# A change to a kernel

A Trainium2 kernel in raw Bass. Each change is traced through the code before it is run; then its result is given, and at the end why.

## The inputs

From the reference program:

~~~python
kernel_name = 'mk_cond_resid_d4_seqx_r2_4bebe5'
~~~

The reference program's inputs, by name, type and shape:

~~~text
x: float32 [32, 128, 2048]
cond_128: float32 [32, 128]
fside_S_0: float32 [128]
L0_cond_W0: float32 [128, 128]
L0_cond_b0: float32 [128]
L0_cond_W1: float32 [128, 128]
L0_cond_b1: float32 [128]
L0_cond_W2: float32 [128, 8]
L0_cond_b2: float32 [8]
L0_cond_weight: float32 [8, 128, 128, 1]
L0_cond_bias_k: float32 [8, 128]
L1_cond_weight: float32 [128, 32, 9]
L1_cond_c_weight: float32 [128, 128]
L2_cond_W0: float32 [128, 128]
L2_cond_b0: float32 [128]
L2_cond_W1: float32 [128, 128]
L2_cond_b1: float32 [128]
L2_cond_W2: float32 [128, 8]
L2_cond_b2: float32 [8]
L2_cond_weight: float32 [8, 128, 128, 1]
L2_cond_bias_k: float32 [8, 128]
L3_cond_W0: float32 [128, 128]
L3_cond_b0: float32 [128]
L3_cond_W1: float32 [128, 128]
L3_cond_b1: float32 [128]
L3_cond_W2: float32 [128, 8]
L3_cond_b2: float32 [8]
L3_cond_weight: float32 [8, 128, 128, 1]
L3_cond_bias_k: float32 [8, 128]
~~~

## The kernel

This version passes the check below. Parts that the changes do not touch are left out, as marked.

~~~python
import itertools
from contextlib import ExitStack
import concourse.bass as bass
from concourse import mybir
F32 = mybir.dt.float32
F32R = mybir.dt.float32r
ALU = mybir.AluOpType
ACT = mybir.ActivationFunctionType
AX_X = mybir.AxisListType.X
P = 128
B = 32
L = 2048
K = 8
PH = 4
G = 4
CG = P // G
T = L // PH
TAPS = 9
SHIFTS = 3
TAPMATS = SHIFTS * PH
# ... lines 21 to 31 stand in the diff
HALVES = 2
PER = PH // HALVES
YBUFS = 4
CONV_A = 18
LAG = 2
LAST_WAIT = 5
N_COND, N_B0, N_B1, N_W0 = 0, B, B + NL, B + 2 * NL
N_W1 = N_W0 + NL * P
N_W2 = N_W1 + NL * P
N_B2 = N_W2 + NL * K
# ... lines 42 to 49 stand in the diff
    if value > 0:
        eng.wait_ge(semaphore, value)
def cond_resid_kernel(nc, x, net, consts, mix, bias, conv, c_weight, w3, out):
    with ExitStack() as ctx:
        def sb(name, shape, dt=F32):
            return ctx.enter_context(nc.sbuf_tensor(name, shape, dt))
        def sem(name):
            return ctx.enter_context(nc.semaphore(name))
        def two(name, shape, dt=F32):
            return [sb(f"{name}{j}", shape, dt) for j in range(2)]
        x_sb = two("x_sb", [P, G, T])
        x_hi = two("x_hi", [P, PER, T], F32R)
        x_lo = two("x_lo", [P, PER, T], F32R)
        x1_hi = two("x1_hi", [P, PH, T + 2], F32R)
        x1_lo = two("x1_lo", [P, PH, T + 2], F32R)
        x2_hi = two("x2_hi", [P, G, T], F32R)
        x2_lo = two("x2_lo", [P, G, T], F32R)
        y_all = sb("y_all", [P, YBUFS, PER, T])
        a0_hi = two("a0_hi", [P, G, P], F32R)
        a0_lo = two("a0_lo", [P, G, P], F32R)
        m_hi = two("m_hi", [P, G, P], F32R)
        m_lo = two("m_lo", [P, G, P], F32R)
        a0_rep = sb("a0_rep", [P, 2, G, PAIR, P])
        m_rep = sb("m_rep", [P, 2, G, PAIR, P])
        a0_all = sb("a0_all", [P, B, P])
        m_all = sb("m_all", [P, B, P])
        conv_hi = sb("conv_hi", [P, TAPMATS, P], F32R)
        conv_lo = sb("conv_lo", [P, TAPMATS, P], F32R)
# ... lines 78 to 87 stand in the diff
        conv_f = sb("conv_f", [P, TAPMATS, P])
        cw_sb = sb("cw_sb", [P, P])
        d_sb = sb("d_sb", [P, B])
        bias_sb = sb("bias_sb", [K, NL, P])
        att3_diag = sb("att3_diag", [K, K, B])
        ones_k = sb("ones_k", [K, P])
        idle_sb = sb("idle_sb", [P, 2 * P], F32R)
        hid0 = sb("hid0", [P, NL, B])
        hid1 = sb("hid1", [P, NL, B])
        lmax = sb("lmax", [NB, 1])
        lsub = sb("lsub", [NB, K])
# ... lines 99 to 124 stand in the diff
        w1_sb = net_sb[:, N_W1:N_W1 + NL * P].rearrange("p (n m) -> p n m", n=NL)
        w2_sb = net_sb[:, N_W2:N_W2 + NL * K].rearrange("p (n k) -> p n k", n=NL)
        b2_sb, ones_sb = net_sb[0:NL, N_B2:N_B2 + K], net_sb[0:NL, N_ONES:N_ONES + NB]
        b0_sb, b1_sb = net_sb[:, N_B0:N_B0 + NL], net_sb[:, N_B1:N_B1 + NL]
        def banks(name, n):
            return ctx.enter_context(nc.psum_tensor(name, [P, n, T], F32))
# ... lines 131 to 137 stand in the diff
        bias_loaded = sem("bias_loaded")
        c_weight_loaded = sem("c_weight_loaded")
        d_ready = sem("d_ready")
        d_saved = sem("d_saved")
        d_loaded = sem("d_loaded")
        conv_loaded = sem("conv_loaded")
        e_loaded = sem("e_loaded")
        x_loaded = [sem(f"x_loaded{j}") for j in range(2)]
        x_first = [sem(f"x_first{j}") for j in range(2)]
# ... lines 147 to 151 left out
        chain = sem("chain")
        pool_chain = sem("pool_chain")
        h_made = [sem(f"h{n}_made") for n in range(2)]
        gelus = [sem(f"gelus{n}") for n in range(2)]
        logits_made = sem("logits_made")
        logits_less_max = sem("logits_less_max")
# ... lines 158 to 172 stand in the diff
        mix_out_a = sem("mix_out_a")
        c_made = sem("c_made")
        bias_out = sem("bias_out")
        c2_att_ready = sem("c2_att_ready")
        e_made = sem("e_made")
        e_out = sem("e_out")
        m_made = sem("m_made")
        m_out = sem("m_out")
# ... lines 181 to 184 left out
        x_hi_done = sem("x_hi_done")
        x_lo_done = sem("x_lo_done")
        l0_done = sem("l0_done")
        x1_hi_done = sem("x1_hi_done")
        x1_lo_done = sem("x1_lo_done")
        conv_done = sem("conv_done")
        x2_hi_done = sem("x2_hi_done")
        x2_lo_done = sem("x2_lo_done")
        y_done = sem("y_done")
        y_out = sem("y_out")
# ... lines 195 to 218 stand in the diff
            def load_half(n, h):
                sp.dma_start(x_sb[n % 2][:, PER * h:PER * (h + 1)],
                             x[n, :, PER * h:PER * (h + 1), :]).then_inc(x_first[h], DMA)
            def load(n):
                wait(sp, x_lo_done, HALVES * (n - 1))
                sp.dma_start(x_sb[n % 2][:], x[n]).then_inc(x_loaded[n % 2], DMA)
            def save(src, scratch, first, last, saved):
                sp.dma_start(scratch[first:last].rearrange("q p x -> p q x"),
                             src[:, PAIR * first:PAIR * last, :].rearrange("p (q n) m -> p q (n m)",
                                                                           n=PAIR)).then_inc(saved, DMA)
            def replicate(scratch, dst, loaded, pair, phases):
                for p in phases:
                    sp.dma_start(dst[rows(p), pair % 2].rearrange("c g n m -> c g (n m)"),
                                 scratch[pair].rearrange("(g c) x -> c g x", g=G)).then_inc(loaded[pair % 2], DMA)
            def replicate_a0(pair, phases):
                if pair < B // PAIR:
                    sp.wait_ge(a0_saved[min(pair, 1)], DMA)
                    wait(sp, a0_split, 2 * PAIR * (pair - 1))
                    replicate(a0_dram, a0_rep, a0_rep_loaded, pair, phases)
            def replicate_m(pair, phases):
                if pair < B // PAIR:
                    sp.wait_ge(m_saved[min(PAIR * pair // QUAD, 1)], DMA)
                    wait(sp, m_split, 2 * PAIR * (pair - 1))
                    replicate(m_dram, m_rep, m_rep_loaded, pair, phases)
            def store_last(p):
                k = HALVES * (B - 1) + p // PER
                if p % 2 == 0:
                    sp.wait_ge(y_out, PH * (B - 1) + p // 2 + 1)
                else:
                    sp.wait_ge(last_out, p // 2 + 1)
                sp.dma_start(out[B - 1, :, p, :], y_all[:, k % YBUFS, p % PER]).then_inc(stored[k % YBUFS], DMA)
            def store(n, h):
# ... lines 251 to 258 stand in the diff
            sp.dma_start(cw_sb[:], c_weight).then_inc(c_weight_loaded, DMA)
            for n in range(1, NL):
                sp.dma_start(mix_f[n], mix[:, n]).then_inc(mix_loaded[n], DMA)
# ... lines 262 to 281 stand in the diff
            sp.wait_ge(e_made, 1)
            sp.wait_ge(bias_out, 1)
            replicate_m(0, range(PH))
            load(3)
            sp.wait_ge(m_out, B // QUAD)
            save(m_all, m_dram, QUAD // PAIR, B // PAIR, m_saved[1])
            for n in range(B):
                part = range(PER * (n % 2), PER * (n % 2 + 1))
# ... lines 290 to 295 left out
                    store(n - 1, 1)
            for p in range(PH):
                store_last(p)
            for j in range(YBUFS):
                parts = HALVES * B // YBUFS + (j in [(HALVES * (B - 1) + h) % YBUFS for h in range(HALVES)])
                sp.wait_ge(stored[j], DMA * parts)
# ... lines 302 to 308 stand in the diff
                pe.matmul(h_ps[layer][n], w, a, start=True, stop=True).then_inc(h_made[layer], 1)
            def logits():
                pe.matmul(logits_ps[0:NB], ones_sb, b2_sb, start=True, stop=False, skip_group_check=True)
                for n in range(NL):
                    pe.wait_ge(gelus[1], n + 1)
                    mm = pe.matmul(logits_ps[rows(n)], hid1[:, n, :], w2_sb[:, n, :], start=False, stop=True,
                                   skip_group_check=True)
                mm.then_inc(logits_made, 1)
# ... lines 317 to 323 stand in the diff
                          stop=True).then_inc(att_t_made, 1)
            def fill(n):
                for _ in range(n):
                    pe.matmul(prep_ps[1][:, 0:2 * P], idle_sb[:, 0:P], idle_sb[:], start=True, stop=True)
# ... lines 328 to 357 stand in the diff
                pe.wait_ge(bias_loaded, DMA)
                pe.wait_ge(ones_set, 1)
                pe.wait_ge(att3_diag_ready, 1)
                pe.wait_ge(d_ready, 1)
                pe.matmul(c0_ps, bias_sb[:, 0, :], att_t[:, 0, :], start=True, stop=True)
                pe.matmul(att3_ps.rearrange("p k n -> p (k n)"), ones_k[:], att3_diag[:].rearrange("j k n -> j (k n)"),
                          start=True, stop=True)
                pe.matmul(c2_ps, bias_sb[:, 1, :], att_t[:, 1, :], start=True, stop=True).then_inc(c_made, 1)
            def bias_e(options):
                if 0 in options:
                    pe.wait_ge(e_loaded, DMA)
                    pe.wait_ge(c2_att_ready, 1)
                    for n in range(1, NL):
                        pe.matmul(e_ps, bias_sb[:, n, :], att_t[:, n, :], start=(n == 1), stop=False)
                for k in options:
                    mm = pe.matmul(e_ps, w3_sb[:, k, :], c2_att[:, k, :], start=False, stop=(k == K - 1))
# ... lines 374 to 392 stand in the diff
                            mm.then_inc(l0_done, 1)
                        yield
            def conv_steps(n, g):
                if n == 0 and g == 0:
# ... lines 397 to 403 stand in the diff
                for j in range(TAPMATS):
                    s, q = j // PH, j % PH
                    for w, a in ((conv_hi, x1_hi), (conv_lo, x1_hi), (conv_hi, x1_lo)):
                        mm = pe.matmul(cv_ps[:, g, :], w[rows(g), j, :], a[n % 2][rows(g), q, s:s + T],
                                       start=(i == 0), stop=(i == steps - 1))
                        i += 1
                        if i == steps:
                            mm.then_inc(conv_done, 1)
                        yield
            def out_bank(n, p):
                return (cv_ps if n == B - 1 else aux_ps)[:, p, :]
            def out_steps(n, p):
                pe.wait_ge(m_split, 2 * (n + 1))
                pe.wait_ge(x2_lo_done, PH * (n + 1))
                if n + 2 < B:
                    pe.wait_ge(x1_lo_done, PH * (n + 2) + p + 1)
                elif n + 2 == B:
                    pe.wait_ge(y_out, PH * (n - 1) + p + 1)
                i, steps = 0, 3 * G
                for g in range(G):
                    for w, a in ((m_hi, x2_hi), (m_lo, x2_hi), (m_hi, x2_lo)):
                        mm = pe.matmul(out_bank(n, p), w[n % 2][rows(p), g, :], a[n % 2][rows(p), g, :],
                                       start=(i == 0), stop=(i == steps - 1))
                        i += 1
                        if i == steps:
                            mm.then_inc(y_done, 1)
# ... lines 430 to 441 left out
                yield from conv_steps(B - 1, g)
                yield from out_steps(B - 2, g)
                for _ in range(LAST_WAIT - LAG * g):
                    yield
                yield from out_steps(B - 1, g)
            def in_turn(quads):
# ... lines 448 to 473 stand in the diff
            def gelu(layer, n):
# ... lines 475 to 498 stand in the diff
                    nc.scalar.activation(x1_hi[n % 2][:, p, 1:T + 1], aux_ps[:, p, :], ACT.Identity,
                                         bias=c0_all[:, n:n + 1]).then_inc(x1_hi_done, 1)
            def x2_out(n):
                if n == 0:
                    act.wait_ge(d_loaded, PH * DMA)
                for g in range(G):
                    act.wait_ge(conv_done, PH * n + g + 1)
                    nc.scalar.activation(x2_hi[n % 2][:, g, :], cv_ps[:, g, :], ACT.Identity,
                                         bias=d_all[:, g, n:n + 1]).then_inc(x2_hi_done, 1)
            def evacuate_y(n, phases=range(PH)):
                for p in phases:
                    k = HALVES * n + p // PER
                    if p % PER == 0:
                        wait(act, stored[k % YBUFS], DMA * (k // YBUFS))
                    act.wait_ge(y_done, PH * n + p + 1)
                    bank = cv_ps if n == B - 1 else aux_ps
                    nc.scalar.activation(y_all[:, k % YBUFS, p % PER, :], bank[:, p, :], ACT.Identity,
                                         bias=e_all[:, n:n + 1]).then_inc(y_out, 1)
# ... lines 517 to 538 stand in the diff
                    x2_out(n - 1)
                if n + 1 < B:
                    x1_out(n + 1)
                if n == 1:
                    act.wait_ge(e_out, 1)
                if 0 < n < B - 2:
# ... lines 545 to 548 left out
            evacuate_y(B - 1, range(0, PH, 2))
        @block.gpsimd
        def _(pool):
            nc.gpsimd.memset(ones_k[:], 1.0).then_inc(ones_set, 1)
            for j in range(2):
                for buf in (x1_hi[j], x1_lo[j]):
# ... lines 555 to 568 stand in the diff
                pool.wait_ge(a0_rep_loaded[pair % 2], DMA * PH * (pair // 2 + 1))
                wait(pool, l0_done, PH * (n - 1))
                nc.gpsimd.tensor_copy(a0_hi[n % 2][:], src).then_inc(a0_split, 1)
                pool.wait_ge(a0_split, 2 * n + 1)
                nc.gpsimd.tensor_tensor(a0_lo[n % 2][:], src, a0_hi[n % 2][:].bitcast(F32),
                                        ALU.subtract).then_inc(a0_split, 1)
            def split_m(n):
                pair = n // PAIR
                src = m_rep[:, pair % 2, :, n % PAIR, :]
                pool.wait_ge(m_rep_loaded[pair % 2], DMA * PH * (pair // 2 + 1))
                wait(pool, y_done, PH * (n - 1))
                nc.gpsimd.tensor_copy(m_hi[n % 2][:], src).then_inc(m_split, 1)
                pool.wait_ge(m_split, 2 * n + 1)
# ... lines 582 to 604 stand in the diff
                split_m(n)
        @block.vector
        def _(dve):
            steps = [0]
            def after(ins):
# ... lines 610 to 627 stand in the diff
                split_x_lo(n, h)
            def x1_out(n):
                for p in range(PH):
                    dve.wait_ge(x1_hi_done, PH * n + p + 1)
                    nc.vector.scalar_tensor_tensor(x1_lo[n % 2][:, p, 1:T + 1], aux_ps[:, p, :], c0_all[:, n:n + 1],
                                                   x1_hi[n % 2][:, p, 1:T + 1].bitcast(F32), ALU.add,
                                                   ALU.subtract).then_inc(x1_lo_done, 1)
            def x2_out(n):
                if n == 0:
                    dve.wait_ge(d_loaded, PH * DMA)
                for g in range(G):
                    dve.wait_ge(x2_hi_done, PH * n + g + 1)
# ... lines 640 to 703 stand in the diff
                k = HALVES * (B - 1) + p // PER
                dve.wait_ge(stored[k % YBUFS], DMA * (k // YBUFS))
                dve.wait_ge(y_done, PH * (B - 1) + p + 1)
                nc.vector.tensor_scalar(y_all[:, k % YBUFS, p % PER, :], cv_ps[:, p, :], e_all[:, B - 1:B], None,
                                        ALU.add).then_inc(last_out, 1)
_INS = ["x", "net", "consts", "mix", "bias", "conv", "c_weight", "w3"]
def kernel(**inputs):
    import numpy as np
    import concourse.bacc as bacc
    from concourse.bass_utils import run_bass_kernel_spmd
    a = {n: np.asarray(v) for n, v in inputs.items()}
    layers = ("L0", "L2", "L3")
    def stack(name, axis):
        return np.stack([a[f"{n}_cond_{name}"] for n in layers], axis=axis)
    taps = a["L1_cond_weight"].reshape(G, CG, CG, TAPS)
    conv = np.zeros((G, CG, SHIFTS, PH, PH, CG), np.float32)
    for s in range(SHIFTS):
        for q in range(PH):
            for p in range(PH):
                k = PH * (s - 1) + q - p + TAPS // 2
# ... lines 724 to 730 stand in the diff
        "net": np.concatenate([a["cond_128"].T, stack("b0", 1), stack("b1", 1), stack("W0", 1).reshape(P, NL * P),
                               stack("W1", 1).reshape(P, NL * P), stack("W2", 1).reshape(P, NL * K),
# ... lines 733 to 740 stand in the diff
        "bias": stack("bias_k", 1).reshape(K, NL * P),
        "w3": w[2].transpose(2, 0, 1).reshape(P, K * P),
        "conv": conv.reshape(P, TAPMATS, P),
        "c_weight": a["L1_cond_c_weight"].T,
    }
    nc = bacc.Bacc("TRN2", target_bir_lowering=False, num_devices=1)
    arrays, args = {}, []
    for name in _INS:
        v = np.ascontiguousarray(laid[name])
        arrays[f"in_{name}_dram"] = v
        args.append(nc.dram_tensor(f"in_{name}_dram", v.shape, mybir.dt.from_np(v.dtype), kind="ExternalInput").ap())
    args.append(nc.dram_tensor("out_dram", (B, P, PH, T), F32, kind="ExternalOutput").ap())
    cond_resid_kernel(nc, *args)
    got = run_bass_kernel_spmd(nc, [arrays], core_ids=[0]).results[0]["out_dram"]
    return np.ascontiguousarray(got.transpose(0, 1, 3, 2)).reshape(B, P, L)
~~~

## The check

Each version is built for the chip and then run in the instruction-level simulator with its race detector on. The run must end, and the outputs must be finite and agree with the reference within bounds. A version can fail by a data race, a semaphore race, a deadlock, NaN or inf, wrong values, a read of memory that it has not written, or a refusal by the build. The simulator fills memory that was never written with NaN and refuses most reads of bytes that still belong to an earlier tile. The race detector takes semaphore waits and drains, with what follows from them, as order. Queue order serves between TensorE's matmuls and transposes, except in the row-tile case below; on another engine it does not order a compute instruction's write after an earlier compute instruction's read, whatever the distance. It also counts as data races, when nothing orders them, two engines on one PSUM bank and 32-partition quadrant, reads included; two matmuls from different row tiles of one tiling mode into one bank and quadrant; and two Pool instructions in which different Q7 cores both read or both write the same 16 partitions, the cores being counted from each operand's start partition. A wait on an engine's compute instruction covers its earlier compute instructions. Most reads of SBUF or PSUM bytes last written under another tensor's name are refused, padding included.

## Change 1, to the kernel above

~~~diff
--- before.py
+++ after.py
@@ -21,11 +21,11 @@
 NL = 3
 OG = 16
 NOG = P // OG
-HO = OG // 2
-HALF_ROWS = P // 2
-ROUND = 2
-ROUNDS = NOG // ROUND
-MIXES = NL * ROUNDS
+HO = OG // G
+LANES = 4
+MIXES = NL * NOG
+BY_SCALAR = [t % 2 == 0 or t == 9 for t in range(MIXES)]
+DIAGONAL = OG * (LANES - 1) + HO
 DMA = 16
 PAIR = 2
 QUAD = 4
@@ -42,8 +42,6 @@
 N_ONES = N_B2 + K
 NB = NL * B
 NET_COLS = N_ONES + NB
-def half_rows(h):
-    return slice(HALF_ROWS * h, HALF_ROWS * (h + 1))
 def rows(g):
     return slice(CG * g, CG * (g + 1))
 def wait(eng, semaphore, value):
@@ -78,10 +76,11 @@
         c0_all = sb("c0_all", [P, B])
         d_all = sb("d_all", [P, G, B])
         e_all = sb("e_all", [P, B])
-        consts_sb = sb("consts_sb", [P, P + OG + HO + 1 + CG])
-        eye_sb, diagonal_sb = consts_sb[:, 0:P], consts_sb[:, P:P + OG]
-        mask_sb = consts_sb[:, P + OG:P + OG + HO]
-        fside_sb, eye32_sb = consts_sb[:, P + OG + HO:P + OG + HO + 1], consts_sb[:, P + OG + HO + 1:]
+        consts_sb = sb("consts_sb", [P, P + DIAGONAL + HO + 1 + CG])
+        eye_sb, diagonal_sb = consts_sb[:, 0:P], consts_sb[:, P:P + DIAGONAL]
+        mask_sb = consts_sb[:, P + DIAGONAL:P + DIAGONAL + HO]
+        fside_sb = consts_sb[:, P + DIAGONAL + HO:P + DIAGONAL + HO + 1]
+        eye32_sb = consts_sb[:, P + DIAGONAL + HO + 1:]
         a0_dram = nc.dram_tensor("a0_pairs", [B // PAIR, P, PAIR * P], F32).ap()
         d_dram = nc.dram_tensor("d_rows", [P, B], F32).ap()
         m_dram = nc.dram_tensor("m_pairs", [B // PAIR, P, PAIR * P], F32).ap()
@@ -99,26 +98,26 @@
         lexp = sb("lexp", [NB, K])
         lsum = sb("lsum", [NB, 1])
         linv = sb("linv", [NB, 1])
-        shares = sb("shares", [NB, 2, K, HO])
-        att_hi = sb("att_hi", [P, NL, B], F32R)
+        shares = sb("shares", [NB, LANES, K, HO])
+        spread = sb("spread", [P, NL, B, HO])
         att_t = sb("att_t", [K, NL, B])
         c2_sb = sb("c2_sb", [P, B])
         c2_att = sb("c2_att", [P, K, B])
-        def by_og(flat, at):
-            return flat[:, at:at + NOG * P].rearrange("p (g m) -> p g m", g=NOG)
         m_flat = m_all[:].rearrange("p n m -> p (n m)")
-        mix_f = [by_og(m_flat, NOG * P * n) for n in range(NL)]
-        mix_diagonal = [m_flat[:, NOG * P * n:NOG * P * n + NOG * (P + OG)].rearrange(
-            "p (g m) -> p g m", g=NOG)[:, :, 0:OG] for n in range(NL)]
+        mix_f, mix_diagonal = [], []
+        for flat in (m_flat[:, 0:2 * NOG * P], m_flat[:, 2 * NOG * P:], a0_rep[:].rearrange("p s g k m -> p (s g k m)")):
+            at = flat.shape[1] - NOG * P
+            mix_f.append(flat[:, at:].rearrange("p (g m) -> p g m", g=NOG))
+            mix_diagonal.append([flat[:, first - skip:first - skip + G * (P + HO)].rearrange(
+                "p (j m) -> p j m", j=G)[:, :, skip:skip + DIAGONAL]
+                for first, skip in ((at, 0), (at + G * P + LANES * OG, P + HO - DIAGONAL))])
         rep_flat = m_rep[:].rearrange("p s g k m -> p (s g k m)")
         net_sb = rep_flat[:, 0:NET_COLS]
         w3_sb = rep_flat[:, K * P:2 * K * P].rearrange("p (k m) -> p k m", k=K)
-        x2_flat = [[b[:].rearrange("p g t -> p (g t)") for b in pair] for pair in (x2_hi, x2_lo)]
-        mix_parts = [[by_og(x2_flat[half][n // 2], NOG * P * (n % 2)) for half in range(2)] for n in range(NL)]
-        def by_batch(flat, at):
-            return flat[:, at:at + B * HO].rearrange("p (b o) -> p b o", b=B)
-        spread = [[by_batch(b[:].rearrange("p j m -> p (j m)"), 0) for b in (conv_hi, conv_lo)]]
-        spread += [[by_batch(x2_flat[half][1], NOG * P + B * HO * n) for half in range(2)] for n in range(NL - 1)]
+        def x_parts(n, h):
+            if n == 1:
+                return x2_hi[1][:, PER * h:PER * (h + 1)], x2_lo[1][:, PER * h:PER * (h + 1)]
+            return x_hi[h][:], x_lo[h][:]
         a23_all = [y_all[:].rearrange("p s q t -> p (s q t)").rearrange("p (n m) -> p n m", n=B), m_all]
         cond_sb = net_sb[:, N_COND:N_COND + B]
         w0_sb = net_sb[:, N_W0:N_W0 + NL * P].rearrange("p (n m) -> p n m", n=NL)
@@ -131,7 +130,6 @@
         cv_ps = banks("cv_ps", G)
         aux_ps = banks("aux_ps", G)
         net_loaded = sem("net_loaded")
-        net1_loaded = sem("net1_loaded")
         net2_loaded = sem("net2_loaded")
         consts_loaded = sem("consts_loaded")
         mix_loaded = [sem(f"mix_loaded{n}") for n in range(NL)]
@@ -158,15 +156,12 @@
         exp_done = sem("exp_done")
         shares_ready = sem("shares_ready")
         att_made = sem("att_made")
-        att_split = sem("att_split")
         ones_set = sem("ones_set")
         idle_set = sem("idle_set")
         att3_diag_ready = sem("att3_diag_ready")
         att_t_made = sem("att_t_made")
         att_t_ready = sem("att_t_ready")
-        spread_hi = [sem(f"spread_hi{n}") for n in range(NL)]
-        spread_lo = [sem(f"spread_lo{n}") for n in range(NL)]
-        mix_split = [sem(f"mix_split{n}") for n in range(NL)]
+        spread_ready = sem("spread_ready")
         mix_made = sem("mix_made")
         mix_eyed = [sem(f"mix_eyed{n}") for n in range(NL)]
         mix_out_v = sem("mix_out_v")
@@ -195,24 +190,22 @@
         last_out = sem("last_out")
         prep_ps = [cv_ps[:, 2, :], cv_ps[:, 3, :], cv_ps[:, 0, :], cv_ps[:, 1, :]]
         RING = len(prep_ps)
-        MIX_RING = 3
-        def mix_bank(n, half):
-            return (*prep_ps, aux_ps[:, 2, :], aux_ps[:, 3, :])[2 * (n % MIX_RING) + half]
-        def mix_columns(n, half):
-            layer, j = n // ROUNDS, ROUND * OG * (n % ROUNDS)
+        mix_ps = [*prep_ps, aux_ps[:, 2, :], aux_ps[:, 3, :], aux_ps[:, 0, :]]
+        MIX_RING = len(mix_ps)
+        def mix_bank(t):
+            return mix_ps[t % MIX_RING].rearrange("p (j b o) -> p b j o", j=G, b=B)
+        def mix_columns(t):
+            layer, u = t // NOG, t % NOG
             to = a0_all if layer == 0 else a23_all[layer - 1]
-            return to[:, :, j:j + ROUND * OG].rearrange("p b (g h o) -> p h g b o", g=ROUND, h=2)[:, half]
+            return to[:, :, OG * u:OG * (u + 1)].rearrange("p b (j o) -> p b j o", j=G)
+        def mix_taken(t):
+            return mix_out_a if BY_SCALAR[t] else mix_out_v, sum(by == BY_SCALAR[t] for by in BY_SCALAR[:t + 1])
         h_ps = [[cv_ps[:, h, 0:B]] + [aux_ps[:, 2 * h + n, 0:B] for n in range(NL - 1)] for h in range(2)]
         logits_ps = cv_ps[:, 2, 0:K]
-        d_ps = aux_ps[:, 1, 128:128 + B]
-        c2_ps = aux_ps[:, 1, 256 + B:256 + 2 * B]
-        att3_ps = aux_ps[:, 0, 256:256 + K * B].rearrange("p (k n) -> p k n", k=K)
-        c0_ps = aux_ps[:, 1, 256:256 + B]
         att_ps = aux_ps[:, 0, 0:NB].rearrange("p (n b) -> p n b", b=B)
-        att_lo_ps = aux_ps[:, 0, 128:128 + NB].rearrange("p (n b) -> p n b", b=B)
         att_t_ps = aux_ps[0:K, 1, 0:NB].rearrange("k (n b) -> k n b", b=B)
-        QUAD_RING = RING - 1
-        e_ps = prep_ps[QUAD_RING][:, 0:B]
+        c0_ps, d_ps, c2_ps, e_ps = (aux_ps[:, 1, P + B * i:P + B * (i + 1)] for i in range(4))
+        att3_ps = aux_ps[:, 1, 2 * P:2 * P + K * B].rearrange("p (k n) -> p k n", k=K)
         block = ctx.enter_context(nc.Block())
         @block.sync
         def _(sp):
@@ -251,8 +244,7 @@
                 k = HALVES * n + h
                 sp.wait_ge(y_out, PH * n + PER * (h + 1))
                 sp.dma_start(out[n, :, PER * h:PER * (h + 1), :], y_all[:, k % YBUFS]).then_inc(stored[k % YBUFS], DMA)
-            sp.dma_start(net_sb[:, :N_W0 + P], net[:, :N_W0 + P]).then_inc(net_loaded, DMA)
-            sp.dma_start(net_sb[:, N_W0 + P:N_W1], net[:, N_W0 + P:N_W1]).then_inc(net1_loaded, DMA)
+            sp.dma_start(net_sb[:, :N_W1], net[:, :N_W1]).then_inc(net_loaded, DMA)
             sp.dma_start(net_sb[:, N_W1:], net[:, N_W1:]).then_inc(net2_loaded, DMA)
             sp.dma_start(mix_f[0], mix[:, 0]).then_inc(mix_loaded[0], DMA)
             sp.dma_start(consts_sb[:], consts).then_inc(consts_loaded, DMA)
@@ -262,20 +254,21 @@
             sp.dma_start(bias_sb[:], bias.rearrange("k (n m) -> k n m", n=NL)).then_inc(bias_loaded, DMA)
             load_half(0, 0)
             load_half(0, 1)
+            sp.dma_start(w3_sb, w3.rearrange("p (k m) -> p k m", k=K)).then_inc(e_loaded, DMA)
             sp.dma_start(conv_f[:], conv).then_inc(conv_loaded, DMA)
-            sp.dma_start(w3_sb, w3.rearrange("p (k m) -> p k m", k=K)).then_inc(e_loaded, DMA)
-            sp.wait_ge(mix_out_v, ROUNDS)
-            sp.wait_ge(mix_out_a, ROUNDS)
+            sp.wait_ge(d_ready, 1)
+            sp.dma_start(d_dram, d_sb[:]).then_inc(d_saved, DMA)
+            sp.wait_ge(*mix_taken(NOG - 2))
+            sp.wait_ge(*mix_taken(NOG - 1))
             save(a0_all, a0_dram, 0, 1, a0_saved[0])
             replicate_a0(0, range(PH))
             load(1)
-            sp.wait_ge(d_ready, 1)
-            sp.dma_start(d_dram, d_sb[:]).then_inc(d_saved, DMA)
             save(a0_all, a0_dram, 1, B // PAIR, a0_saved[1])
             load(2)
             sp.wait_ge(d_saved, DMA)
             for p in range(PH):
                 sp.dma_start(d_all[rows(p)], d_dram.rearrange("(g c) b -> c g b", g=G)).then_inc(d_loaded, DMA)
+            sp.wait_ge(mix_made, MIXES)
             replicate_a0(1, range(PH))
             sp.wait_ge(m_out, 1)
             save(m_all, m_dram, 0, QUAD // PAIR, m_saved[0])
@@ -302,7 +295,7 @@
         @block.tensor
         def _(pe):
             def hidden(layer, n):
-                pe.wait_ge(net2_loaded if layer else net1_loaded if n else net_loaded, DMA)
+                pe.wait_ge(net2_loaded if layer else net_loaded, DMA)
                 if layer:
                     pe.wait_ge(gelus[0], n + 1)
                 w, a = (w1_sb[:, n, :], hid0[:, n, :]) if layer else (w0_sb[:, n, :], cond_sb)
@@ -317,7 +310,7 @@
             def attention():
                 pe.wait_ge(consts_loaded, DMA)
                 pe.wait_ge(shares_ready, 1)
-                pe.matmul(att_ps.rearrange("p n b -> p (n b)"), shares[:].rearrange("q h k o -> q (h k o)"),
+                pe.matmul(att_ps.rearrange("p n b -> p (n b)"), shares[:].rearrange("q c k o -> q (c k o)"),
                           eye_sb[0:NB, 0:NB], start=True, stop=True).then_inc(att_made, 1)
                 bias_d()
                 pe.matmul(att_t_ps.rearrange("k n b -> k (n b)"), shares[:, 0, :, 0], eye_sb[0:NB, 0:NB], start=True,
@@ -328,30 +321,29 @@
             def bias_d():
                 pe.wait_ge(c_weight_loaded, DMA)
                 pe.matmul(d_ps, cw_sb[:], cond_sb, start=True, stop=True)
-            def mixture(n):
-                layer, j = n // ROUNDS, n % ROUNDS
-                wait(pe, mix_out_v, n + 1 - MIX_RING)
-                wait(pe, mix_out_a, n + 1 - MIX_RING)
-                (w_hi, w_lo), (a_hi, a_lo) = mix_parts[layer], spread[layer]
-                for k, (w, a) in enumerate(((w_hi, a_hi), (w_lo, a_hi), (w_hi, a_lo))):
-                    if j == 0:
-                        pe.wait_ge(mix_split[layer], min(k, 1) + 1)
-                        pe.wait_ge((spread_hi, spread_lo)[k // 2][layer], 1)
-                    for i in range(ROUND):
-                        for h in range(2):
-                            mm = pe.matmul(mix_bank(n, h)[:, B * HO * i:B * HO * (i + 1)],
-                                           w[half_rows(h), ROUND * j + i, :],
-                                           a[half_rows(h)].rearrange("p b o -> p (b o)"), start=(k == 0 and i == 0),
-                                           stop=(k == 2), skip_group_check=True)
-                mm.then_inc(mix_made, 1)
+            def mixtures(first):
+                layer, h = first // NOG, first % NOG // LANES
+                pe.wait_ge(mix_eyed[layer], 2)
+                pe.wait_ge(spread_ready, layer + 1)
+                for j in range(G):
+                    for c in range(LANES):
+                        t = first + c
+                        if j == 0 and MIX_RING <= t:
+                            pe.wait_ge(*mix_taken(t - MIX_RING))
+                        elif j == 0 and t == MIX_RING - 1:
+                            pe.wait_ge(spread_ready, NL)
+                        mm = pe.matmul(mix_ps[t % MIX_RING][:, P * j:P * (j + 1)], mix_f[layer][rows(c), G * h + j, :],
+                                       spread[rows(c), layer].rearrange("p b o -> p (b o)"), start=True, stop=True)
+                        if j == G - 1:
+                            mm.then_inc(mix_made, 1)
             def quad_product(m):
                 if m == 0:
-                    pe.wait_ge(mix_out_v, MIXES)
-                    pe.wait_ge(mix_out_a, MIXES)
-                wait(pe, m_out, m + 1 - QUAD_RING)
+                    pe.wait_ge(*mix_taken(MIXES - 2))
+                    pe.wait_ge(*mix_taken(MIXES - 1))
+                wait(pe, m_out, m + 1 - RING)
                 for k in range(QUAD):
                     n = QUAD * m + k
-                    mm = pe.matmul(prep_ps[m % QUAD_RING][:, P * k:P * (k + 1)], a23_all[0][:, n, :],
+                    mm = pe.matmul(prep_ps[m % RING][:, P * k:P * (k + 1)], a23_all[0][:, n, :],
                                    a23_all[1][:, n, :], start=True, stop=True)
                 mm.then_inc(m_made, 1)
             def biases():
@@ -374,19 +366,19 @@
                 return mm
             def layer0_steps(n, p):
                 if n == 0 and p == 0:
-                    pe.wait_ge(spread_lo[NL - 1], 1)
-                    pe.wait_ge(att_t_ready, 1)
-                    pe.wait_ge(c2_att_ready, 1)
-                    pe.wait_ge(bias_out, 1)
+                    pe.wait_ge(e_out, 1)
                 pe.wait_ge(a0_split, 2 * (n + 1))
                 wait(pe, y_out, PH * (n - 3) + p + 1)
+                if n in (1, 2):
+                    pe.wait_ge(x1_lo_done, PH * (n - 1) + p + 1)
                 i, steps = 0, 3 * G
                 for g in range(G):
                     h = g // PER
                     if g % PER == 0:
                         pe.wait_ge(x_lo_done, HALVES * n + h + 1)
-                    for w, a in ((a0_hi, x_hi), (a0_lo, x_hi), (a0_hi, x_lo)):
-                        mm = pe.matmul(aux_ps[:, p, :], w[n % 2][rows(p), g, :], a[h][rows(p), g % PER, :],
+                    hi, lo = x_parts(n, h)
+                    for w, a in ((a0_hi, hi), (a0_lo, hi), (a0_hi, lo)):
+                        mm = pe.matmul(aux_ps[:, p, :], w[n % 2][rows(p), g, :], a[rows(p), g % PER, :],
                                        start=(i == 0), stop=(i == steps - 1))
                         i += 1
                         if i == steps:
@@ -397,7 +389,6 @@
                     pe.wait_ge(conv_split, 2)
                     pe.wait_ge(zero_cols, 4)
                     pe.wait_ge(m_out, B // QUAD)
-                    pe.wait_ge(e_out, 1)
                 pe.wait_ge(x1_lo_done, PH * (n + 1))
                 wait(pe, x2_lo_done, PH * (n - 1) + g + 1)
                 i, steps = 0, 3 * TAPMATS
@@ -448,26 +439,28 @@
                 while sum([next(q, True) is None for q in quads]):
                     pass
             pe.wait_ge(idle_set, 1)
-            fill(8)
+            fill(7)
             for n in range(NL):
                 hidden(0, n)
             for n in range(NL):
                 hidden(1, n)
             logits()
-            fill(7)
+            fill(8)
             attention()
-            for n in range(MIXES):
-                mixture(n)
+            mixtures(0)
+            mixtures(LANES)
             biases()
+            mixtures(2 * LANES)
+            mixtures(3 * LANES)
+            mixtures(4 * LANES)
+            bias_e(range(0, 4))
+            mixtures(5 * LANES)
+            bias_e(range(4, K)).then_inc(e_made, 1)
             for m in range(4):
                 quad_product(m)
-            bias_e(range(0, 4))
             in_turn([layer0_steps(0, p) for p in range(PH)])
-            quad_product(4)
-            quad_product(5)
-            bias_e(range(4, K)).then_inc(e_made, 1)
-            quad_product(6)
-            quad_product(7)
+            for m in range(4, B // QUAD):
+                quad_product(m)
             in_turn([lane(g) for g in range(G)])
         @block.scalar
         def _(act):
@@ -475,24 +468,19 @@
                 bias, to = ((b0_sb, hid0), (b1_sb, hid1))[layer]
                 act.wait_ge(h_made[layer], n + 1)
                 nc.scalar.activation(to[:, n, :], h_ps[layer][n], ACT.Gelu, bias=bias[:, n:n + 1]).then_inc(gelus[layer], 1)
-            def mix_evacuate(n):
-                act.wait_ge(mix_made, n + 1)
-                nc.scalar.activation(mix_columns(n, 1),
-                                     mix_bank(n, 1).rearrange("p (g b o) -> p g b o", g=ROUND, b=B),
-                                     ACT.Identity).then_inc(mix_out_a, 1)
+            def mix_evacuate(t):
+                act.wait_ge(mix_made, t + 1)
+                nc.scalar.activation(mix_columns(t), mix_bank(t), ACT.Identity).then_inc(mix_out_a, 1)
             for layer in range(2):
                 for n in range(NL):
                     gelu(layer, n)
             act.wait_ge(logits_less_max, 1)
             nc.scalar.activation(lexp[:], lsub[:], ACT.Exp, accum_out=lsum[:]).then_inc(exp_done, 1)
-            def split_x_hi(n, h):
-                act.wait_ge((x_loaded[1] if n else x_first[h]), DMA)
-                wait(act, l0_done, PH * n)
-                wait(act, x_hi_done, (HALVES * n + h) * n)
-                nc.scalar.activation(x_hi[h][:], x_sb[n][:, PER * h:PER * (h + 1)], ACT.Identity).then_inc(x_hi_done, 1)
-            def split_mix_hi(n):
-                act.wait_ge(mix_eyed[n], 1)
-                nc.scalar.activation(mix_parts[n][0], mix_f[n], ACT.Identity).then_inc(mix_split[n], 1)
+            def split_second_x_hi(h):
+                act.wait_ge(x_loaded[1], DMA)
+                act.wait_ge(x_hi_done, HALVES + h)
+                nc.scalar.activation(x_parts(1, h)[0], x_sb[1][:, PER * h:PER * (h + 1)],
+                                     ACT.Identity).then_inc(x_hi_done, 1)
             def x1_out(n, phases=range(PH)):
                 for p in phases:
                     act.wait_ge(l0_done, PH * n + p + 1)
@@ -517,22 +505,19 @@
             def m_evacuate(m):
                 act.wait_ge(m_made, m + 1)
                 nc.scalar.activation(m_all[:, QUAD * m:QUAD * (m + 1), :].rearrange("p n m -> p (n m)"),
-                                     prep_ps[m % QUAD_RING], ACT.Identity).then_inc(m_out, 1)
-            split_mix_hi(1)
-            split_mix_hi(2)
-            for n in range(MIXES):
-                mix_evacuate(n)
-            split_x_hi(0, 0)
-            split_x_hi(0, 1)
-            for m in range(4):
-                m_evacuate(m)
+                                     prep_ps[m % RING], ACT.Identity).then_inc(m_out, 1)
+            for t in range(MIXES):
+                if BY_SCALAR[t]:
+                    mix_evacuate(t)
+            m_evacuate(0)
+            split_second_x_hi(0)
+            m_evacuate(1)
+            split_second_x_hi(1)
+            m_evacuate(2)
+            m_evacuate(3)
             act.wait_ge(bias_out, 1)
-            x1_out(0, range(0, PER))
-            m_evacuate(4)
-            x1_out(0, range(PER, PH))
-            m_evacuate(5)
-            split_x_hi(1, 1)
-            for m in range(6, B // QUAD):
+            x1_out(0)
+            for m in range(4, B // QUAD):
                 m_evacuate(m)
             for n in range(B):
                 if 0 < n:
@@ -555,14 +540,15 @@
                     nc.gpsimd.memset(buf[:, :, 0:T + 2:T + 1].bitcast(F32), 0.0).then_inc(zero_cols, 1)
             def add_identity(n):
                 pool.wait_ge(mix_loaded[n], DMA)
-                nc.gpsimd.tensor_tensor(mix_diagonal[n], mix_diagonal[n],
-                                        diagonal_sb.unsqueeze(1).to_broadcast([P, NOG, OG]),
-                                        ALU.add).then_inc(mix_eyed[n], 1)
-            def split_mix_lo(n):
-                pool.wait_ge(mix_eyed[n], 1)
-                pool.wait_ge(mix_split[n], 1)
-                nc.gpsimd.tensor_tensor(mix_parts[n][1], mix_f[n], mix_parts[n][0].bitcast(F32),
-                                        ALU.subtract).then_inc(mix_split[n], 1)
+                for diagonal in mix_diagonal[n]:
+                    nc.gpsimd.tensor_tensor(diagonal, diagonal, diagonal_sb.unsqueeze(1).to_broadcast([P, G, DIAGONAL]),
+                                            ALU.add).then_inc(mix_eyed[n], 1)
+            def split_first_x(h):
+                pool.wait_ge(x_first[h], DMA)
+                src, (hi, lo) = x_sb[0][:, PER * h:PER * (h + 1)], x_parts(0, h)
+                nc.gpsimd.tensor_copy(hi, src).then_inc(x_hi_done, 1)
+                pool.wait_ge(x_hi_done, h + 1)
+                nc.gpsimd.tensor_tensor(lo, src, hi.bitcast(F32), ALU.subtract).then_inc(x_lo_done, 1)
             def split_a0(n):
                 pair = n // PAIR
                 src = a0_rep[:, pair % 2, :, n % PAIR, :]
@@ -582,23 +568,21 @@
                 nc.gpsimd.tensor_tensor(m_lo[n % 2][:], src, m_hi[n % 2][:].bitcast(F32),
                                         ALU.subtract).then_inc(m_split, 1)
             pool.wait_ge(consts_loaded, DMA)
-            add_identity(0)
-            split_mix_lo(0)
-            add_identity(1)
-            add_identity(2)
-            split_mix_lo(1)
-            split_mix_lo(2)
+            pool.wait_ge(shares_ready, 1)
+            for n in range(1, NL):
+                add_identity(n)
+            for h in range(HALVES):
+                split_first_x(h)
+            split_a0(0)
+            split_a0(1)
             pool.wait_ge(conv_loaded, DMA)
             for q in range(PH):
                 centre = conv_f[:, PH + q, rows(q)]
                 nc.gpsimd.tensor_tensor(centre, centre, eye32_sb, ALU.add).then_inc(pool_chain, 1)
             pool.wait_ge(pool_chain, PH)
-            pool.wait_ge(mix_made, ROUNDS)
             nc.gpsimd.tensor_copy(conv_hi[:], conv_f[:]).then_inc(conv_split, 1)
             pool.wait_ge(conv_split, 1)
             nc.gpsimd.tensor_tensor(conv_lo[:], conv_f[:], conv_hi[:].bitcast(F32), ALU.subtract).then_inc(conv_split, 1)
-            split_a0(0)
-            split_a0(1)
             for n in range(B):
                 if n + 2 < B:
                     split_a0(n + 2)
@@ -610,18 +594,19 @@
                 steps[0] += 1
                 ins.then_inc(chain, 1)
                 dve.wait_ge(chain, steps[0])
-            def mix_evacuate(n):
-                dve.wait_ge(mix_made, n + 1)
-                nc.vector.tensor_copy(mix_columns(n, 0),
-                                      mix_bank(n, 0).rearrange("p (g b o) -> p g b o", g=ROUND,
-                                                               b=B)).then_inc(mix_out_v, 1)
+            def mix_evacuate(t):
+                dve.wait_ge(mix_made, t + 1)
+                nc.vector.tensor_copy(mix_columns(t), mix_bank(t)).then_inc(mix_out_v, 1)
             def split_x_lo(n, h):
                 dve.wait_ge(x_hi_done, HALVES * n + h + 1)
-                nc.vector.tensor_tensor(x_lo[h][:], x_sb[n % 2][:, PER * h:PER * (h + 1)], x_hi[h][:].bitcast(F32),
+                wait(dve, x_lo_done, (HALVES + h) * (n == 1))
+                hi, lo = x_parts(n, h)
+                nc.vector.tensor_tensor(lo, x_sb[n % 2][:, PER * h:PER * (h + 1)], hi.bitcast(F32),
                                         ALU.subtract).then_inc(x_lo_done, 1)
             def split_x_hi(n, h):
                 dve.wait_ge(x_loaded[n % 2], DMA * ((n + 1) // 2 if n % 2 else n // 2))
-                wait(dve, l0_done, PH * n)
+                wait(dve, l0_done, PH * (n if n > 2 else 1))
+                dve.wait_ge(x_hi_done, HALVES * n + h)
                 nc.vector.tensor_copy(x_hi[h][:], x_sb[n % 2][:, PER * h:PER * (h + 1)]).then_inc(x_hi_done, 1)
             def split_x(n, h):
                 split_x_hi(n, h)
@@ -640,64 +625,57 @@
                     nc.vector.scalar_tensor_tensor(x2_lo[n % 2][:, g, :], cv_ps[:, g, :], d_all[:, g, n:n + 1],
                                                    x2_hi[n % 2][:, g, :].bitcast(F32), ALU.add,
                                                    ALU.subtract).then_inc(x2_lo_done, 1)
-            def spread_part(layer, half):
-                src = (att_ps, att_lo_ps)[half][:, layer, :]
-                nc.vector.tensor_tensor(spread[layer][half], src.unsqueeze(2).to_broadcast([P, B, HO]),
-                                        mask_sb.unsqueeze(1).to_broadcast([P, B, HO]),
-                                        ALU.mult).then_inc((spread_hi, spread_lo)[half][layer], 1)
+            def spread_shares(layer):
+                nc.vector.tensor_tensor(spread[:, layer], att_ps[:, layer, :].unsqueeze(2).to_broadcast([P, B, HO]),
+                                        mask_sb.unsqueeze(1).to_broadcast([P, B, HO]), ALU.mult).then_inc(spread_ready, 1)
             nc.vector.memset(idle_sb[:].bitcast(F32), 0.0).then_inc(idle_set, 1)
             dve.wait_ge(logits_made, 1)
             after(nc.vector.tensor_reduce(lmax[:], logits_ps[0:NB], AX_X, ALU.max))
             nc.vector.tensor_tensor(lsub[:], logits_ps[0:NB], lmax[:].to_broadcast([NB, K]),
                                     ALU.subtract).then_inc(logits_less_max, 1)
-            dve.wait_ge(mix_eyed[0], 1)
-            nc.vector.tensor_copy(mix_parts[0][0], mix_f[0]).then_inc(mix_split[0], 1)
+            dve.wait_ge(consts_loaded, DMA)
+            dve.wait_ge(mix_loaded[0], DMA)
+            for diagonal in mix_diagonal[0]:
+                nc.vector.tensor_tensor(diagonal, diagonal, diagonal_sb.unsqueeze(1).to_broadcast([P, G, DIAGONAL]),
+                                        ALU.add).then_inc(mix_eyed[0], 1)
             dve.wait_ge(exp_done, 1)
             after(nc.vector.reciprocal(linv[:], lsum[:]))
-            nc.vector.tensor_scalar(shares[:], lexp[:].unsqueeze(1).unsqueeze(3).to_broadcast([NB, 2, K, HO]), linv[:],
+            nc.vector.tensor_scalar(shares[:], lexp[:].unsqueeze(1).unsqueeze(3).to_broadcast([NB, LANES, K, HO]), linv[:],
                                     None, ALU.mult).then_inc(shares_ready, 1)
-            dve.wait_ge(consts_loaded, DMA)
             dve.wait_ge(att_made, 1)
-            spread_part(0, 0)
-            nc.vector.tensor_copy(att_hi[:], att_ps).then_inc(att_split, 1)
-            dve.wait_ge(att_split, 1)
-            nc.vector.tensor_tensor(att_lo_ps, att_ps, att_hi[:].bitcast(F32), ALU.subtract).then_inc(att_split, 1)
-            dve.wait_ge(att_split, 2)
-            spread_part(0, 1)
-            spread_part(1, 0)
-            spread_part(1, 1)
+            for layer in range(NL):
+                spread_shares(layer)
             dve.wait_ge(att_t_made, 1)
             nc.vector.tensor_copy(att_t[:], att_t_ps).then_inc(att_t_ready, 1)
             nc.vector.tensor_tensor(att3_diag[:], att_t_ps[:, 2, :].unsqueeze(1).to_broadcast([K, K, B]),
                                     eye_sb[0:K, 0:K].unsqueeze(2).to_broadcast([K, K, B]),
                                     ALU.mult).then_inc(att3_diag_ready, 1)
             nc.vector.tensor_scalar(d_sb[:], d_ps, fside_sb, None, ALU.add).then_inc(d_ready, 1)
-            mix_evacuate(0)
-            spread_part(2, 0)
-            mix_evacuate(1)
-            spread_part(2, 1)
-            for n in range(2, MIXES):
-                mix_evacuate(n)
-            split_x_lo(0, 0)
-            split_x_lo(0, 1)
+            for t in range(2 * LANES):
+                if not BY_SCALAR[t]:
+                    mix_evacuate(t)
             dve.wait_ge(c_made, 1)
             nc.vector.tensor_copy(c0_all[:], c0_ps).then_inc(bias_out, 1)
             after(nc.vector.tensor_copy(c2_sb[:], c2_ps))
             nc.vector.tensor_tensor(c2_att[:], att3_ps, c2_sb[:].unsqueeze(1).to_broadcast([P, K, B]),
                                     ALU.mult).then_inc(c2_att_ready, 1)
-            split_x_hi(1, 0)
+            for t in range(2 * LANES, MIXES):
+                if not BY_SCALAR[t]:
+                    mix_evacuate(t)
+            dve.wait_ge(e_made, 1)
+            nc.vector.tensor_copy(e_all[:], e_ps).then_inc(e_out, 1)
+            split_x_lo(1, 0)
+            split_x_lo(1, 1)
             dve.wait_ge(bias_out, 1)
             x1_out(0)
-            split_x_lo(1, 0)
-            split_x_lo(1, 1)
-            dve.wait_ge(e_made, 1)
-            nc.vector.tensor_copy(e_all[:], e_ps).then_inc(e_out, 1)
+            split_x(2, 0)
+            split_x(2, 1)
             for n in range(B + 1):
                 if 0 < n:
                     x2_out(n - 1)
                 if n + 1 < B:
                     x1_out(n + 1)
-                if n + 2 < B:
+                if 2 < n + 2 < B:
                     split_x(n + 2, 0)
                     split_x(n + 2, 1)
             for p in range(1, PH, 2):
@@ -724,7 +702,7 @@
                 if 0 <= k < TAPS:
                     conv[:, :, s, q, p, :] = taps[:, :, :, k].transpose(0, 2, 1)
     def by_columns(m):
-        return m.reshape(K, NOG, 2, HO, P).transpose(2, 0, 3, 1, 4).reshape(P, NOG, P)
+        return m.reshape(K, 2, LANES, G, HO, P).transpose(2, 0, 4, 1, 3, 5).reshape(P, NOG, P)
     w = [a[f"{n}_cond_weight"][..., 0] for n in layers]
     laid = {
         "x": a["x"].reshape(B, G, CG, T, PH).transpose(0, 4, 2, 1, 3).reshape(B, P, G, T),
@@ -733,8 +711,9 @@
                                np.concatenate([np.concatenate([stack("b2", 0), np.eye(NL, dtype=np.float32).repeat(B, 1)],
                                                               axis=1),
                                                np.zeros((P - NL, K + NB), np.float32)])], axis=1),
-        "consts": np.concatenate([np.eye(P, dtype=np.float32), np.eye(OG, dtype=np.float32).reshape(2, 1, HO, OG).repeat(K, 1).reshape(P, OG),
-                                  np.tile(np.eye(HO, dtype=np.float32), (2 * K, 1)),
+        "consts": np.concatenate([np.eye(P, dtype=np.float32), np.eye(LANES * OG, DIAGONAL, dtype=np.float32).reshape(
+                                      LANES, 1, OG, DIAGONAL)[:, :, :HO].repeat(K, 1).reshape(P, DIAGONAL),
+                                  np.tile(np.eye(HO, dtype=np.float32), (LANES * K, 1)),
                                   a["fside_S_0"].reshape(P, 1),
                                   np.tile(np.eye(CG, dtype=np.float32), (G, 1))], axis=1),
         "mix": np.stack([by_columns(w[0]), by_columns(w[1].transpose(0, 2, 1)), by_columns(w[2])], axis=1),
~~~

### Trace

1. Hunks in diff order.
- Constants: HO=16//4=4, LANES=4, MIXES=24, BY_SCALAR, DIAGONAL=52; `half_rows` removed.
- SBUF: `consts_sb` 217 columns, `shares` [96,4,8,4], new `spread`; `att_hi` removed. `mix_f` moves to `m_all` and `a0_rep`; `x_parts` puts x of n=1 in `x2_hi[1]`/`x2_lo[1]`.
- Semaphores: split ones dropped, `spread_ready` added.
- PSUM: seven-bank `mix_ps` ring; `e_ps`, c0, d, c2 and att3 all in aux bank 1.
- SP: merged net load, d store earlier, new waits.
- PE: `mixtures`, quad ring 4, `layer0_steps` waits, new order.
- ACT, Pool, DVE: evacuation by t, first x split on Pool, second on ACT+DVE, third before DVE's loop.
- Host: `by_columns` and consts.

2. Layout. `by_columns` gives partition (c,k,ho) and block g=4h+j for output column 64h+16c+4j+ho. `mixtures(first)` takes block `G * h + j` and `rows(c)`, with t=first+c and u=4h+c. `mix_columns` writes 16u+4j+o. For first=12: layer 1, h=1, c=2 gives t=14, u=6, columns 96..111 = 64+32+4j+o. `mask_sb` is an eye of 4 tiled 32 times, so `spread` keeps only ho==o. The sum over k is the intended mixture. `shares` flattens to 128 columns in order (c k o), matching those partitions.

3. Identity. Row (c,k,ho) needs column 64h+16c+4j+ho. For h=0 the view covers at+132j+i, i<52, with i=16c+ho. For h=1, first=at+576 and skip=80, so it covers at+576+132j+i, which is block 4+j, column 64+4j+i. The h=1 slice ends at at+576-80+528=at+1024, exactly the end of the flat. The consts row is `eye(64,52)[16c+ho]`, at most 51. Values agree, and the two adds touch disjoint bytes.

4. Does reuse of `m_all` destroy weights early? at=1024, so mix_f[0] is m_all columns 1024..2047, mix_f[1] is 3072..4095, and mix_f[2] is a0_rep slot 1. Layer 2 evacuates into `m_all` from t=16, after `mix_made`≥17. That count comes after every layer 0 and 1 matmul on PE. Slot 1 is refilled only after `sp.wait_ge(mix_made, MIXES)`; `replicate_a0(0)` touches slot 0. Pool and DVE identity writes precede PE through `mix_eyed`≥2. The tensor names are unchanged, since these are views. Closed.

5. Ring. Banks in order: cv2, cv3, cv0, cv1, aux2, aux3, aux0. t=0..5 use banks whose earlier readers (GELU, logits) finish before `shares_ready`. t=6 enters aux0, where `att_ps` is read by DVE; `pe.wait_ge(spread_ready, NL)` covers that. t=7 waits `mix_taken(0)`=(mix_out_a,1); t=16 waits t=9, scalar count 6 (0,2,4,6,8,9); t=18 waits t=11, vector count 5 (1,3,5,7,11); t=23 waits t=16. Both engines evacuate in rising t, so the counts match.

6. Row tiles. In one call the four lanes use row tiles 0..3 and four consecutive ring slots, hence different banks. A reused bank changes row tile (t=0 tile 0, t=7 tile 3), but the wait on the evacuation of t-7 orders the two. The earlier fills on cv3 span all rows and are another tiling mode. All matmuls are start and stop, so no partial sum depends on written-bits there. Moving and stationary operands are both F32 and start at 32c.

7. Aux bank 1. att_t takes 0:96, c0/d/c2/e 128:256, att3 256:512. PE's `biases` waits `att3_diag_ready` and `d_ready`, so DVE's reads are over. DVE reads c0, c2, att3 after `c_made`; `bias_e` waits `c2_att_ready`, after those reads. Does another start clear e's bits between its two halves? The Trainium skill's page "PSUM — Partial Sum Buffer" says a first_mm clears its whole bank by quadrant; between the halves only `mixtures(20)` runs, which never uses aux1. `e_ps` is read after `e_made`, and layer 0 waits `e_out` before touching aux1. Closed.

8. Quads and layer 0. `quad_product(0)` waits takes 22 (scalar) and 23 (vector), so a23 is complete and all ring banks are free, aux0, aux2 and aux3 included. The quad ring of four reuses a bank at m=4 after `m_out`≥1. Conv into cv waits `m_out`≥8. `layer0_steps(1,p)` waits `x1_lo_done`≥p+1 and n=2 waits ≥5+p: the DVE read of bank p, itself after ACT's. Can that wait hang? x1_out(1) needs only `l0_done`≥5+p, and ACT and DVE reach it in loop trip n=0, with no conv ahead. The lane body is left out, but neither wait needs PE work from after it.

9. x splits. Pool raises `x_hi_done` to 1, 2 and `x_lo_done` to 1, 2. ACT waits `x_hi_done`≥2 then 3 and raises it to 3, 4. DVE waits `x_lo_done`≥2, 3 for n=1, and `x_hi_done`≥4, 5 for n=2. Each threshold therefore has one possible set of increments. `load(2)` waits `x_lo_done`≥2, so x_sb[0] is read out; `load(3)` waits 4, so x_sb[1] is too. x_hi for n=2 waits `l0_done`≥4, enough because n=1 reads x2 buffers; n=3 waits 12. x2_hi[1] is rewritten by `x2_out(1)` after `conv_done`≥5, which follows layer 0 of n=1 through `x1_lo_done`≥8. x2_lo[1] follows `x2_hi_done`.

10. Blocking order. SP waits `d_ready`, then takes 6 and 7, needing only layer 0 mixtures, whose identity is on DVE. Pool adds layers 1 and 2 before waiting on `a0_rep_loaded`. PE: `biases` before t=8, matching DVE's `c_made` wait before t=11. DVE's `e_made` wait follows t=23, and PE issues that last e matmul right after mixtures(20). ACT: m_evacuate(0), x split of half 0 (x from `load(1)`), m_evacuate(1), x split of half 1, m_evacuate(2) and (3), then x1_out(0), whose layer 0 needs a0_split≥2 and x_lo_done≥2 from Pool. PE issues quads 4..7 after layer 0. SP's `m_out`≥1 wait precedes `load(3)`, and `x_lo_done`≥4 needs only ACT's second split. No cycle.

11. Removed waits. `conv_hi` no longer holds spread, so dropping Pool's `mix_made` wait is safe. `e_out` moved from conv to the earlier layer 0. The net load covers W0 whole. net ends at column 934, below w3 at 1024; `replicate_m(0)` still waits `e_made`.

12. Space in bytes per partition. x_sb, x_hi, x_lo 32768; x1 pairs 32896; x2 pairs 32768; y_all 16384; a0/m splits 16384; reps 16384; a0_all, m_all 32768; conv 18432: 198784. cw 512, d_sb 128, bias 1536, att3_diag 1024, ones 512, idle 1024, hid 768, softmax pieces 76, c0/d/e 768, consts 868, shares 512, spread 1536, att_t 384, c2 pair 1152: 10800. The total is 209584 against about 212,800, about 3,200 to spare; 32-byte padding of the small ones does not use that up.

13. Operands. Pool touches only SBUF. `spread_shares` has one PSUM input. Evacuations have three free dimensions with 4-byte elements. Nothing illegal appears.

14. No fault is found. The riskiest access is layer 2's evacuation over `m_all`, where mix_f[0] and mix_f[1] lay; `mix_made`≥17 orders it. Next is t=6 in aux0, closed by `spread_ready`≥3. The forecast is a pass; the left-out lane lines are the remaining doubt.

Verdict before the run: it passes the check (chance of passing: 86 in 100).

### Result

The version passed the check. It also gave the right result on a Trainium2 chip.

## Why change 1 passed

A near version failed with a data race:

~~~text
PsumBankConflict: PSUM bank conflict (core 0): PE WRITE(aux_ps) and the earlier Activation READ(aux_ps) both use PSUM bank 4, partitions 0-31, and nothing orders them: the earlier instruction is Activation instruction #35 and engine PE is only synchronized with Activation instructions through #34.
Prior Instruction I-9647 : ACT Activation wait:S[l0_done]>=5 out=[dt.float32r@x1_hi1_set+1:[[2056, 128], [1, 512]]] in=[dt.float32@aux_ps_set:[[2048, 128], [1, 512]], dt.float32@c0_all_set+1:[[32, 128], [1, 1]], 1, 0] func=ActivationFunctionType.Identity  update:S[x1_hi_done]++1
[cut]
~~~

From that version to this one:

~~~diff
--- before.py
+++ after.py
@@ -370,6 +370,6 @@
                 pe.wait_ge(a0_split, 2 * (n + 1))
                 wait(pe, y_out, PH * (n - 3) + p + 1)
-                if n == 1:
-                    pe.wait_ge(x1_lo_done, p + 1)
+                if n in (1, 2):
+                    pe.wait_ge(x1_lo_done, PH * (n - 1) + p + 1)
                 i, steps = 0, 3 * G
                 for g in range(G):
~~~

The easiest break was PE rewriting an aux bank with batch 2's layer 0 before ACT and DVE had read batch 1's sums. The change puts DVE's `split_x(2, 0)` and `split_x(2, 1)` ahead of `x1_out(1)`. Before it, `split_x(n + 2, 0)` followed `x1_out(n + 1)`, so `layer0_steps`' wait for `x_lo_done` of at least 5 also covered those reads. In the new order it does not. `wait(pe, y_out, PH * (n - 3) + p + 1)` is at most 0 for n=2, hence no wait.

`pe.wait_ge(x1_lo_done, PH * (n - 1) + p + 1)` restores the order: 5 for n=2, p=0, and DVE's increment itself follows `x1_hi_done` of at least 5, ACT's read. From n=3 the split again follows `x1_out(n - 1)`.

The near version had this wait for n=1 only. Its message names ACT's read of `aux_ps` with `wait:S[l0_done]>=5`, which is `x1_out(1)` at p=0, writing x1_hi1. The PE instruction is cut; likely it is `layer0_steps(2, 0)`. The rule is in the check and message: two engines on one PSUM bank and quadrant must be ordered, reads included. The Trainium skill's PSUM page gives the same pair as a hardware error.

The trace in hindsight. The forecast was right. Step 8 decided it: it quotes the n=2 threshold of 5+p and says DVE's read follows ACT's, though it does not see that the moved splits made the wait necessary.

Step 10 is false in "`x_lo_done`≥4 needs only ACT's second split": DVE raises that count in `split_x_lo(1, 1)`, which stands after `dve.wait_ge(e_made, 1)`. That still closes no cycle.

The other counts hold on recount, the 209584 bytes included. Step 8 left the lane body open, as it is not printed; the pass settles that doubt for the simulator, and the chip gave the right result.

To carry over. When a change moves an engine's instruction ahead of its PSUM reads, check whether a wait on that instruction's semaphore had been ordering those reads before the next matmul into the bank, and for every early trip where other waits are still zero.
